# A change to a kernel

A Trainium2 kernel in raw Bass. Each change is traced through the code before it is run; then its result is given, and at the end why.

## The inputs

From the reference program:

~~~python
kernel_name = 'mk_gps_d1_gnn_r8_2c2934'
~~~

The reference program's inputs, by name, type and shape:

~~~text
x: float32 [1250, 1024]
src: int32 [40000]
dst: int32 [40000]
edge_type_8: int32 [40000]
L0_gnn_weight: float32 [8, 1024, 1024]
L0_gnn_root: float32 [1024, 1024]
L0_gnn_bias: float32 [1024]
L0_gnn_w_gate: float32 [2048, 1024]
L0_gnn_b_gate: float32 [1024]
L0_mix_Wq: float32 [1024, 1024]
L0_mix_Wk: float32 [1024, 1024]
L0_mix_Wv: float32 [1024, 1024]
L0_mix_Wg: float32 [1024, 1024]
L0_mix_bg: float32 [1024]
L0_mix_Wo: float32 [1024, 1024]
L0_ffn_W_f: float32 [1024, 2048]
L0_ffn_b_f: float32 [1024]
L0_ffn_W_i: float32 [1024, 2048]
L0_ffn_b_i: float32 [1024]
L0_ffn_W_o: float32 [1024, 2048]
L0_ffn_b_o: float32 [1024]
L0_ffn_W_c: float32 [1024, 2048]
L0_ffn_b_c: float32 [1024]
~~~

## The kernel

This version passes the check below. Parts that the changes do not touch are left out, as marked.

~~~python
from contextlib import ExitStack
import concourse.bass as bass
from concourse import mybir
F32 = mybir.dt.float32
F32R = mybir.dt.float32r
BF16 = mybir.dt.bfloat16
I16 = mybir.dt.int16
I32 = mybir.dt.int32
ALU = mybir.AluOpType
ACT = mybir.ActivationFunctionType
AX = mybir.AxisListType
N = 1250
D = 1024
E = 40000
R = 8
T = 10
K = D // 128
H = 512
# ... lines 19 to 29 left out
COLS_OF = [40, 23, 21, 19, 18, 17, 16, 15, 14, 12]
# ... lines 31 to 34 left out
HALF_R = R // 2
RING = 5
XS = 4
U_AT = [0, 4096, 8192, 12288, 18432, 22528, 26624, 38912, 43008, 47104]
U_SEMS, TH_SEMS = 6, 4
# ... lines 40 to 48 left out
Y_, R_, V_, K_, X_, G_, Q_, O_, C_, I_, T_, F_ = range(12)
# ... lines 50 to 67 left out
FINAL = UNITS - 1
# ... lines 69 to 76 stand in the diff
    return min(128, N - t * 128)
# ... lines 78 to 82 left out
    return sum(in_res(p) and KIND[p] in STORED for p in range(q % 3, q + 1, 3))
# ... lines 84 to 86 left out
def step_tick(j):
    h = STEPS[j][0]
    n = COLS + 2 * T * h
    return K * SUMS_FROM[h] + (j - COLS * h) * (K * (SUMS_TO[h] - SUMS_FROM[h])) // n
STEP_AT = {}
for _j in range(len(STEPS)):
# ... lines 93 to 101 stand in the diff
    return (size + 31) // 32 * 32
class Tally:
    def __init__(self, sem):
        self.sem, self.n = sem, 0
# ... lines 106 to 108 left out
    def wait(self, engine):
        engine.wait_ge(self.sem, self.n)
def build(nc, x, src, dst, edge_type, weight, root, bias, w_gate, b_gate, Wq, Wk, Wv, Wg, bg, Wo,
          W_iT, b_i, W_oT, b_o, W_cT, b_c, out):
    with ExitStack() as ctx:
        def sem(name):
            return ctx.enter_context(nc.semaphore(name))
# ... lines 116 to 121 stand in the diff
        ua_d = dram("ua_d", [N, D])
        v_d = dram("v_d", [N, D])
        zx_d = dram("zx_d", [N, D])
        g_d = dram("g_d", [N, D])
        u_d = dram("u_d", [T * 128, D])
        th_d = dram("th_d", [N, D])
        base_d = dram("base_d", [N, D])
        x1_d = dram("x1_d", [N, D])
# ... lines 130 to 134 left out
        def rows(t):
            return slice(t * 128, t * 128 + width(t))
        def half(h):
            return slice(h * H, (h + 1) * H)
        top = [up(nc.sbuf_base)]
        def at(offset, name, shape, dt=F32):
            return nc.alloc_sbuf_tensor_at(name, shape, dt, offset=offset)
        def put(name, shape, dt=F32):
# ... lines 143 to 148 left out
        ident = put("ident", [128, 128])
        iota = put("iota", [128, 128])
        stats = put("stats", [128, 16])
# ... lines 152 to 158 left out
        res = put("res", [128, 3, H])
# ... lines 160 to 165 stand in the diff
        M = top[0]
        end = nc.sbuf_usable_end
        xr = at(M, "xr", [128, XS, D])
        xnb = at(M + 16384, "xnb", [128, XS, D])
# ... lines 170 to 175 left out
        samples = at(e_at + 8992, "samples", [128, EC // RUN])
# ... lines 177 to 182 stand in the diff
        cnt = at(M + 44704, "cnt", [128, 2, T])
# ... lines 184 to 225 left out
        og = at(M, "og", [128, T, D])
        part = at(M + 40960, "part", [128, 2, 4, 128])
        rden = at(M + 45056, "rden", [128, 2, 4, 2])
        assert M + 49472 <= end
        cring = at(M, "cring", [128, 3, 3, H])
        A = at(M + 18432, "A", [128, T, H])
# ... lines 232 to 237 stand in the diff
        agg = ctx.enter_context(nc.psum_tensor("agg", [128, 2, H], F32))
        tp = ctx.enter_context(nc.psum_tensor("tp", [128, 2, H], F32))
        misc = ctx.enter_context(nc.psum_tensor("misc", [128, H], F32))
        def turned_rows(w):
            return tp[:, :, :].rearrange("p h (b n) -> p (h b) n", n=128)[:, :, 0:w]
        w_raw = [sem(f"w_raw{i}") for i in range(2 * GRAN)]
        w_hi, w_lo, prod = sem("w_hi"), sem("w_lo"), sem("prod")
# ... lines 245 to 248 left out
        x_in = [sem(f"x_in{i}") for i in range(XS)]
        xn_st = [sem(f"xn_st{i}") for i in range(XS)]
# ... lines 251 to 256 stand in the diff
        key_made, key_st, keys_in, ranked, held_made, tabled = (
# ... lines 258 to 265 left out
        x_rows = [sem(f"x_rows{h}") for h in range(2)]
# ... lines 267 to 276 left out
        num_done, num_out, gated, o_turned, o_hi, o_lo = (
            sem(n) for n in ("num_done", "num_out", "gated", "o_turned", "o_hi", "o_lo"))
        xs_in = [sem(f"xs_in{i}") for i in range(2)]
        tx_in = [sem(f"tx_in{i}") for i in range(2)]
        th_st = [sem(f"th_st{i}") for i in range(TH_SEMS)]
        u_in = [sem(f"u_in{i}") for i in range(U_SEMS)]
        th_tanh, th_made, u_turned, u_hi, u_lo = (
            sem(n) for n in ("th_tanh", "th_made", "u_turned", "u_hi", "u_lo"))
        c_in = [sem(f"c_in{i}") for i in range(3)]
        p_made, x1_made, x1_st, ln2_var, ln2_root, ln2_ready, ln2_done, x1_turned, x1_hi, x1_lo = (
# ... lines 287 to 293 stand in the diff
                 C_: w_gate[0:D, :], I_: W_iT, T_: W_cT, F_: W_oT}[kind]
            return a[:, half(h)]
# ... lines 296 to 305 left out
        def split_beside(q):
            if q < 20:
                return {17: range(8, 9), 18: range(9, 11), 19: range(11, 12)}.get(q, range(0))
            s, i = UNIT[q]
            n = GRAN * (s + 1) + i // 2 - 1
# ... lines 311 to 316 stand in the diff
            if KIND[q] in BY_ACT:
                engine.wait_ge(evac_a, BY_ACT_TO[q])
            else:
                engine.wait_ge(evac_v, BY_DVE_TO[q])
# ... lines 321 to 327 stand in the diff
        def free_res(engine, q):
            p = max((p for p in range(q % 3, q, 3) if in_res(p)), default=None)
            if p is None:
                return
            if KIND[p] in STORED:
                wait_stored(engine, p)
            if KIND[p] == K_:
                s, t = UNIT[p]
                engine.wait_ge(kv_done, T * STAGE[s][2] + t + 1)
            if KIND[p] == Q_:
                engine.wait_ge(num_done, att_index(p) + 1)
            if KIND[p] == C_:
                engine.wait_ge(ln2_done, 2 * (UNIT[p][1] + 1))
        def turn_at(kind, h, ahead, q):
# ... lines 342 to 354 stand in the diff
        @block.sync
        def _(sp):
            def load_w(n):
                s, g = divmod(n, GRAN)
                if s >= 2:
                    sp.wait_ge(prod, LAST[s - 2] + 1)
                sp.dma_start(granule(Wraw, n), source_of(s)[g * 256:(g + 1) * 256, :].rearrange("(b p) n -> p b n", p=128)
# ... lines 362 to 367 stand in the diff
                    wait_evicted(sp, LAST[BIASED[n - 2]])
                if STAGE[s][0] == I_ and n < 8:
                    for o in (place(O_, 1, T - 2), place(O_, 1, T - 1)):
# ... lines 371 to 374 left out
            def store_unit(q):
# ... lines 376 to 387 left out
                if kind == Y_:
                    first_row = r % HALF_R * N + i * 128
                    to = y_d[r // HALF_R][first_row:first_row + width(i), half(h)]
# ... lines 391 to 440 left out
            def load_g(h, g):
                for t in group_tiles(g):
                    wait_stored(sp, place(G_, h, t))
                sp.dma_start(og[:, 3 * g:3 * g + 3, half(h)], g_d[g * 384:g * 384 + 384, half(h)]
                             .rearrange("(t p) n -> p t n", p=128)).then_inc(g_in[3 * h + g], 16)
# ... lines 446 to 451 stand in the diff
                    wait_evicted(sp, place(O_, (n - 2) // T, (n - 2) % T))
                else:
                    wait_evicted(sp, LAST[stage_of(G_, 1)])
                sp.dma_start(bias_sb[0:width(t), t % 2, :], xs_d[rows(t), half(h)]).then_inc(xs_in[t % 2], 16)
            def load_tx(t):
                if t < 2:
# ... lines 458 to 474 stand in the diff
                    sp.wait_ge(x1_made, n - 2)
# ... lines 476 to 480 left out
                wait_stored(sp, place(O_, h, t))
                for i, a in enumerate((th_d, zx_d, base_d)):
                    sp.dma_start(cring[0:width(t), n % 3, i, :], a[rows(t), half(h)]).then_inc(c_in[n % 3], 16)
# ... lines 484 to 489 stand in the diff
                    sp.wait_ge(out_made, n - 2)
                else:
                    sp.wait_ge(x1_made, 2 * T)
                if h == 1:
# ... lines 494 to 500 stand in the diff
                sp.sem_inc(x_done, 16)
# ... lines 502 to 537 left out
            sp.dma_start(raw_edges[1:EP, 3, :], dst[EC - 1:E - 1].rearrange("(p c) -> p c", p=EP - 1)
# ... lines 539 to 558 stand in the diff
                    if i == 2 and s + 1 in BIASED:
# ... lines 560 to 585 left out
                    if q == place(Q_, 1, 10):
                        load_xs(0, 0)
                    if q == place(Q_, 1, 11):
# ... lines 589 to 607 stand in the diff
                            load_tx(t + 2)
                    for h2 in range(2):
                        for t in range(T):
                            if q == place(C_, h2, t) - 1:
                                load_c(T * h2 + t)
                            if q == place(F_, h2, t) - 1:
                                load_f(T * h2 + t)
                if q:
# ... lines 616 to 621 stand in the diff
            for i in range(3):
                sp.wait_ge(res_st[i], 16 * (max(stores_to(q) for q in range(i, UNITS, 3)) + (i == FINAL % 3)))
            sp.wait_ge(x1_st, 16 * T)
            for i in range(XS):
                sp.wait_ge(xn_st[i], 16 * x_tiles(i))
                sp.wait_ge(xs_st[i], 16 * x_tiles(i))
            for t in range(T):
# ... lines 629 to 650 stand in the diff
                nc.tensor.matmul(misc[:, 0:2], ones_all[:, :], bad[:, 6:8], start=True, stop=True).then_inc(bad_mm, 1)
# ... lines 652 to 668 left out
            def read_out(q):
# ... lines 670 to 673 left out
                elif a >= 2:
                    pe.wait_ge(num_out, reads_to(a - 2))
                wait_evicted(pe, q)
                for j, t in enumerate(group_tiles(g)):
# ... lines 678 to 707 stand in the diff
                if q and k == 6 and KIND[q - 1] == K_:
# ... lines 709 to 720 stand in the diff
# ... lines 721 to 733 left out
            for q in range(UNITS):
# ... lines 735 to 738 left out
                for k in range(K):
# ... lines 740 to 761 left out
                    elif q != FINAL:
                        to = acc[0:width(i), q % 3, :]
# ... lines 764 to 769 left out
                for e, c in enumerate(FINAL_PARTS):
# ... lines 771 to 775 left out
                    mm.then_inc(prod, 1)
        @block.scalar
        def _(act):
            def hi_w(n):
                s, g = divmod(n, GRAN)
                act.wait_ge(w_raw[n % (2 * GRAN)], 16 * (n // (2 * GRAN) + 1))
# ... lines 782 to 790 stand in the diff
                free_res(act, q)
                act.wait_ge(prod, q + 1)
                nc.scalar.copy(res[0:width(i), q % 3, :], acc[0:width(i), q % 3, :]).then_inc(evac_a, 1)
            def exponent(q):
# ... lines 795 to 800 left out
                act.wait_ge(prod, q + 1)
                nc.scalar.activation(a, p, ACT.Relu, scale=-1.0).then_inc(neg, 1)
                act.wait_ge(neg, T * h + i + 1 if kind == K_ else 2 * T + 12 * h + i + 1)
# ... lines 804 to 811 stand in the diff
                nc.scalar.activation(sc[:, 0:1], sc[:, 2:3], ACT.Sqrt).then_inc(ln2_root, 1)
            def normalize_x1(t):
                act.wait_ge(ln2_ready, t + 1)
                if t == 0:
                    act.wait_ge(x1_st, 16 * T)
                if t >= 2:
                    act.wait_ge(x1_turned, t - 1)
                else:
                    wait_th_stored(act, 7)
                w, scale = width(t), x1_scale[0:width(t), t % 2, :]
                for to, of in ((lnb[0:w, t % 2, :], res[0:w, place(C_, 1, t) % 3, :]), (A[0:w, t, :], A[0:w, t, :])):
                    nc.scalar.activation(to, of, ACT.Identity, bias=scale[:, 3:4], scale=scale[:, 1:2]
                                         ).then_inc(ln2_done, 1)
# ... lines 825 to 867 left out
            for q in range(UNITS + 1):
                if q == place(Q_, 0, 0):
                    general_sums()
                for k in range(K):
# ... lines 872 to 880 left out
                    if q and k == 4 and KIND[q - 1] == T_:
                        cell_tanh(q - 1)
                    if q == UNITS:
                        continue
# ... lines 885 to 909 stand in the diff
            def chain(instruction):
                step.inc(instruction)
                step.wait(dve)
            def lo_w(n):
# ... lines 914 to 923 stand in the diff
                for h in range(2):
                    step.inc(nc.vector.bn_stats(stats[0:w, 6 * h:6 * h + 6], xr[0:w, t % XS, half(h)]))
# ... lines 926 to 932 left out
                chain(nc.vector.tensor_scalar(work, work, -0.5, 1.5, ALU.mult, ALU.add))
                chain(nc.vector.tensor_tensor(y, y, work, ALU.mult))
# ... lines 935 to 944 stand in the diff
# ... lines 945 to 1080 left out
            def final_evict():
                for e, c in enumerate(FINAL_PARTS):
# ... lines 1083 to 1085 left out
                    dve.wait_ge(prod, FINAL + 1 + e)
                    w = width(T - 1)
                    nc.vector.tensor_tensor(res[0:w, FINAL % 3, c], final_sums(e),
                                            bias_sb[0:w, (len(BIASED) - 1) % 2, c], ALU.add).then_inc(evac_v, 1)
# ... lines 1090 to 1096 stand in the diff
                    chain(nc.vector.tensor_tensor(a, a, A[0:w, T - 1, c], ALU.mult))
                    nc.vector.tensor_tensor(a, a, fx[0:w, (2 * T - 1) % 3, c], ALU.add).then_inc(out_made, 1)
# ... lines 1099 to 1250 left out
            def scale_x1(t):
                sc = x1_scale[0:width(t), t % 2, :]
                dve.wait_ge(ln2_root, t + 1)
                chain(nc.vector.reciprocal(sc[:, 1:2], sc[:, 0:1]))
                chain(nc.vector.scalar_tensor_tensor(sc[:, 6:7], sc[:, 1:2], sc[:, 2:3], sc[:, 1:2], ALU.mult, ALU.mult))
                chain(nc.vector.tensor_scalar(sc[:, 6:7], sc[:, 6:7], -0.5, 1.5, ALU.mult, ALU.add))
                chain(nc.vector.tensor_tensor(sc[:, 1:2], sc[:, 1:2], sc[:, 6:7], ALU.mult))
                nc.vector.scalar_tensor_tensor(sc[:, 3:4], sc[:, 4:5], -1.0, sc[:, 1:2], ALU.mult, ALU.mult
                                               ).then_inc(ln2_ready, 1)
            def make_cell(q):
# ... lines 1261 to 1264 left out
                nc.vector.tensor_tensor(a, a, res[0:width(t), q % 3, :], ALU.mult).then_inc(cell, 1)
            def make_out(q):
                s, t = UNIT[q]
                n, w = T * STAGE[s][2] + t, width(t)
                a = res[0:w, q % 3, :]
# ... lines 1270 to 1276 stand in the diff
                half_k = slice(4 * h, 4 * h + 4)
                nc.vector.tensor_tensor(aTlo[:, half_k, rows(0)], turned_rows(128)[:, half_k, :],
                                        aThi[:, half_k, rows(0)].bitcast(F32), ALU.subtract).then_inc(x_lo, 1)
# ... lines 1280 to 1288 left out
            for q in range(UNITS + 1):
                for k in range(K):
# ... lines 1291 to 1298 left out
                    if q and k == 2:
# ... lines 1300 to 1306 left out
                        elif kind == F_:
# ... lines 1308 to 1317 stand in the diff
                        count_below(2 * (q - 23) + k // 6)
# ... lines 1319 to 1352 left out
                    if k == 4:
                        for n in split_beside(q):
# ... lines 1355 to 1366 stand in the diff
                        attend(q - 1)
        @block.gpsimd
        def _(pool):
            step = Tally(pool_step)
# ... lines 1371 to 1380 stand in the diff
                chain(nc.gpsimd.tensor_copy(tmp[0:EP, :], raw_edges[0:EP, 2, :]))
                step.inc(nc.gpsimd.tensor_scalar(code[0:EP, :], code[0:EP, :], float(CODES), None, ALU.mult))
# ... lines 1383 to 1397 left out
            def gather(j):
# ... lines 1399 to 1401 left out
                if c < COLS_OF[t]:
                    a, index, top = y_d[h], edge[:, h, COL0[t] + c, 0:1], HALF_R * N
# ... lines 1404 to 1412 left out
            def general_sums():
                pool.wait_ge(meta_done, 1)
                general = pool.value_load(meta[0:1, 0:1], min_val=0, max_val=1)
                with pool.If(general > 0):
                    pool.wait_ge(xc_st, 16)
                    with pool.Fori(0, T * EC) as i:
# ... lines 1419 to 1423 left out
                        for h in range(2):
# ... lines 1425 to 1427 left out
                            pool.indirect_dma_start(
                                x_raw[0:EP, :].bitcast(F32), None, y_d[h],
                                bass.IndirectOffsetOnAxis(ap=x_idx[0:EP, 2 * h:2 * h + 1], axis=0),
                                bounds_check=HALF_R * N - 1, oob_is_err=False).then_inc(x_rows[h], 16)
# ... lines 1432 to 1434 left out
            step.wait(pool)
# ... lines 1436 to 1442 stand in the diff
                                    allow_small_or_imprecise_dtypes=True))
# ... lines 1444 to 1453 left out
            nc.gpsimd.iota(odd_places[:, :], pattern=[[2, 2 * RUN]], base=1, channel_multiplier=0,
# ... lines 1455 to 1463 stand in the diff
                pool.wait_ge(xs_st[i], 16 * x_tiles(i))
# ... lines 1465 to 1498 left out
            for a in range(24):
                h, i = divmod(a, 12)
                g, pair = i // 4, 4 * h + i % 4
                pool.wait_ge(num_out, reads_to(a))
                pool.wait_ge(g_in[3 * h + g], 16 * (2 if g == 2 else 1))
                for w, t, n in ((128, 3 * g, slice(0, 3)), (width(T - 1), T - 1, slice(3, 4)))[0:2 if g == 2 else 1]:
                    o = og[0:w, t:t + n.stop - n.start, pair * 128:(pair + 1) * 128]
# ... lines 1506 to 1514 stand in the diff
                pool.wait_ge(c_in[n % 3], 48 * (n // 3 + 1))
                chain(nc.gpsimd.tensor_tensor(c[:, 1, :], c[:, 1, :], c[:, 0, :], ALU.mult))
                nc.gpsimd.tensor_tensor(c[:, 2, :], c[:, 2, :], c[:, 1, :], ALU.add).then_inc(p_made, 1)
def kernel(**inputs):
# ... lines 1519 to 1521 left out
    names = ["x", "src", "dst", "edge_type_8", "L0_gnn_weight", "L0_gnn_root", "L0_gnn_bias", "L0_gnn_w_gate",
# ... lines 1523 to 1534 stand in the diff
    args.append(nc.dram_tensor("out_x", [N, D], F32, kind="ExternalOutput").ap())
# ... lines 1536 to 1538 left out
~~~

## The check

Each version is built for the chip and then run in the instruction-level simulator with its race detector on. The run must end, and the outputs must be finite and agree with the reference within bounds. A version can fail by a data race, a semaphore race, a deadlock, NaN or inf, wrong values, a read of memory that it has not written, or a refusal by the build. The simulator fills memory that was never written with NaN and refuses most reads of bytes that still belong to an earlier tile.

## Change 1, to the kernel above

~~~diff
--- before.py
+++ after.py
@@ -69,8 +69,13 @@
 FINAL_PARTS = (slice(0, H // 2), slice(H // 2, H))
 BY_ACT_TO = [sum(k in BY_ACT for k in KIND[:q + 1]) for q in range(UNITS)]
 BY_DVE_TO = [sum(k not in BY_ACT for k in KIND[:q + 1]) for q in range(UNITS)]
-LN_AT = {1: 2, 2: 3, 4: 4, 6: 5, 7: 6, 8: 7, 9: 8, 10: 9}
-TURN_AT = {1: 1, 3: 2, 5: 3, 7: 4, 8: 5, 9: 6, 10: 7, 11: 8, 12: 9}
+LN_AT = {1: 2, 2: 3, 5: 4, 6: 5, 7: 6, 8: 7, 10: 8, 11: 9}
+TURN_AT = {1: 1, 3: 2, 5: 3, 7: 4, 8: 5, 9: 6, 10: 7, 12: 8, 13: 9}
+TURNED_BY_PE = 3
+QUARTER = D // 4
+TAIL = N - 32
+XS_AT = {4: (0,), 5: (1, 2, 3), 6: (4,), 7: (5,), 8: (6,), 9: (7,), 11: (8,), 12: (9,)}
+NEXT_X_AT = {5: (0,), 6: (1, 2, 3), 8: (4,), 9: (5,)}
 def place(kind, h, i, r=0):
     return POS[stage_of(kind, h, r), i]
 def width(t):
@@ -93,9 +98,10 @@
     STEP_AT.setdefault(step_tick(_j), []).append(_j)
 def group_tiles(g):
     return range(3 * g, T if g == 2 else 3 * g + 3)
-TURN_O_AT = {place(Q_, 1, 6 + t): t for t in range(3)}
-TURN_O_AT |= {place(Q_, 1, 10): 3, place(Q_, 1, 11): 4, place(O_, 0, 0): 5}
-TURN_O_AT |= {place(O_, 0, t - 4): t for t in range(6, T)}
+TURN_O_AT = {place(Q_, 1, 7 + t): t for t in range(3)}
+TURN_O_AT |= {place(Q_, 1, 11): 3, place(O_, 0, 0): 4, place(O_, 0, 1): 5}
+TURN_O_AT |= {place(O_, 0, t - 3): t for t in range(6, T)}
+STORE_O_AT = {place(Q_, 1, 6): 0, place(Q_, 1, 10): 1, place(O_, 0, 2): 2}
 def reads_to(a):
     return a + 1 + sum(m // 4 % 3 == 2 for m in range(a + 1))
 def up(size):
@@ -116,6 +122,8 @@
         def dram(name, shape, dt=F32):
             return nc.dram_tensor(name, shape, dt).ap()
         xn_d = dram("xn_d", [N, D])
+        o_d = dram("o_d", [N, D])
+        x1n_d = dram("x1n_d", [N, D])
         xs_d = dram("xs_d", [N, D])
         y_d = [dram(f"y_d{h}", [HALF_R * N, D]) for h in range(2)]
         ur_d = dram("ur_d", [N, D])
@@ -160,6 +168,7 @@
         bias_sb = put("bias_sb", [128, 2, H])
         aThi = put("aThi", [128, K, N], F32R)
         aTlo = put("aTlo", [128, K, N], F32R)
+        aTraw = at(top[0] - up(4 * K * N), "aTraw", [128, K, N])
         Whi = put("Whi", [128, 2, K, H], F32R)
         Wlo = put("Wlo", [128, 2, K, H], F32R)
         Wraw = at(top[0] - 8 * K * H, "Wraw", [128, 2, K, H])
@@ -177,6 +186,8 @@
         odd_places = at(e_at + 9024, "odd_places", [128, 2 * RUN])
         next_places = at(e_at + 9536, "next_places", [128, 2 * RUN])
         assert e_at + 10048 <= M + 44512
+        zx = at(M + 45312, "zx", [128, 2, D])
+        assert M + 53504 <= end
         nodes = at(M + 44512, "nodes", [128, T], I32)
         node_code = at(M + 44576, "node_code", [128, T])
         turned_key = at(M + 44640, "turned_key", [128, T])
@@ -232,6 +243,7 @@
         tx = at(M + 30720, "tx", [128, 2, D])
         uio = [at(M + o, f"uio{t}", [128, D]) for t, o in enumerate(U_AT)]
         lnb = at(M + 38912, "lnb", [128, 2, H])
+        zx1 = at(M + 43008, "zx1", [128, 2, D])
         fx = at(M, "fx", [128, 3, H])
         assert M + 51200 <= end
         acc = ctx.enter_context(nc.psum_tensor("acc", [128, 3, H], F32))
@@ -251,6 +263,10 @@
         xs_st = [sem(f"xs_st{i}") for i in range(XS)]
         ln_var, ln_root, ln_done, xs_made, x_turned, x_hi, x_lo = (
             sem(n) for n in ("ln_var", "ln_root", "ln_done", "xs_made", "x_turned", "x_hi", "x_lo"))
+        z_in = [sem(f"z_in{i}") for i in range(2)]
+        z_turned = sem("z_turned")
+        rows_st = sem("rows_st")
+        o_in = sem("o_in")
         edges_in, edges_made, tail_made, codes_st, samples_in = (
             sem(n) for n in ("edges_in", "edges_made", "tail_made", "codes_st", "samples_in"))
         place_const, run_made, runs_in = sem("place_const"), sem("run_made"), sem("runs_in")
@@ -287,7 +303,6 @@
             sem(n) for n in ("p_made", "x1_made", "x1_st", "ln2_var", "ln2_root", "ln2_ready", "ln2_done",
                              "x1_turned", "x1_hi", "x1_lo"))
         gate_act, cell, cell_th, out_made = (sem(n) for n in ("gate_act", "cell", "cell_th", "out_made"))
-        f_in = [sem(f"f_in{i}") for i in range(3)]
         def source_of(s):
             kind, r, h = STAGE[s]
             a = {Y_: weight[r], R_: root, V_: Wv, K_: Wk, X_: w_gate[D:2 * D, :], G_: Wg, Q_: Wq, O_: Wo,
@@ -311,6 +326,14 @@
             return range(n, n + 1) if s + 1 < STAGES and i in (2, 4, 6, 8) else range(0)
         def with_halves(t):
             return t + 2
+        def quarter_transfers(t):
+            return 8 if t == T - 1 else 4
+        def quarters_in(t, places):
+            return 16 * sum(quarter_transfers(p) for p in range(t % places, t + 1, places))
+        def x_quarters_in(t):
+            return 16 * sum(quarter_transfers(p) for p in range(t, TURNED_BY_PE - 1, -2))
+        def blocks(a):
+            return a.rearrange("(m n) f -> n m f", n=32)
         def x_tiles(i):
             return len(range(i, T, XS))
         def wait_evicted(engine, q):
@@ -321,7 +344,7 @@
         def wait_stored(engine, q):
             engine.wait_ge(res_st[q % 3], 16 * stores_to(q))
         def wait_th_stored(engine, t):
-            engine.wait_ge(th_st[t % TH_SEMS], 16 * (t // TH_SEMS + 1))
+            engine.wait_ge(th_st[t % TH_SEMS], quarters_in(t, TH_SEMS))
         def att_index(q):
             s, i = UNIT[q]
             return STAGE[s][2] * 12 + i
@@ -342,13 +365,17 @@
             t = q - ahead - place(kind, h, 0)
             return t if 0 <= t < T else None
         def u_turn(q):
-            return turn_at(O_, 1, 2, q)
+            return turn_at(O_, 1, 3, q)
+        def x1_norm(q):
+            return turn_at(C_, 1, 1, q)
         def x1_turn(q):
-            return turn_at(C_, 1, 3, q)
+            return turn_at(C_, 1, 4, q)
         def read_bank(a, j):
             return agg[:, a % 2, j * 130:(j + 1) * 130] if j < 3 else misc[:, a % 2 * 130:a % 2 * 130 + 130]
         def final_sums(e):
             return (agg[:, 0, :] if e else acc[:, FINAL % 3, :])[0:width(T - 1), 0:H // 2]
+        def f_count(n):
+            return 48 * len(range(n % 3, 2 * T, 3)) + 16 * (n // 3 + 1)
         def gate_count(q):
             return sum(k in (G_, I_, T_, F_) for k in KIND[:q + 1])
         block = ctx.enter_context(nc.Block())
@@ -362,6 +389,23 @@
                              ).then_inc(w_raw[n % (2 * GRAN)], 16)
             def load_x(t):
                 sp.dma_start(xr[0:width(t), t % XS, :], x[rows(t), :]).then_inc(x_in[t % XS], 16)
+            def load_quarters(to, of, t, done):
+                for a in range(4):
+                    part = to[32 * a:32 * a + 32, :].rearrange("p (m f) -> p m f", f=QUARTER)
+                    cols = slice(a * QUARTER, (a + 1) * QUARTER)
+                    if t < T - 1:
+                        sp.dma_start(part, blocks(of[rows(t), cols])).then_inc(done, 16)
+                    else:
+                        sp.dma_start(part[:, 0:3, :], blocks(of[t * 128:t * 128 + 96, cols])).then_inc(done, 16)
+                        sp.dma_start(part[:, 3, :], of[TAIL:N, cols]).then_inc(done, 16)
+            def load_z(t):
+                sp.wait_ge(xn_st[t % XS], 16 * (t // XS + 1))
+                if t >= TURNED_BY_PE + 2:
+                    sp.wait_ge(z_turned, t - TURNED_BY_PE - 1)
+                else:
+                    sp.wait_ge(x_turned, with_halves(t - 2))
+                    sp.wait_ge(xs_made, t - 1)
+                load_quarters(zx[:, t % 2, :], xn_d, t, z_in[t % 2])
             def load_bias(n):
                 s = BIASED[n]
                 if n >= 2:
@@ -446,6 +490,18 @@
                 if g == 2:
                     sp.dma_start(og[0:width(T - 1), T - 1, half(h)], g_d[rows(T - 1), half(h)]
                                  ).then_inc(g_in[3 * h + g], 16)
+            def store_o(g):
+                sp.wait_ge(gated, reads_to(12 + 4 * g + 3))
+                sp.dma_start(o_d[g * 384:g * 384 + 384, :].rearrange("(t p) n -> p t n", p=128), og[:, 3 * g:3 * g + 3, :]
+                             ).then_inc(rows_st, 16)
+                if g == 2:
+                    sp.dma_start(o_d[rows(T - 1), :], og[0:width(T - 1), T - 1, :]).then_inc(rows_st, 16)
+            def load_o(g):
+                sp.wait_ge(rows_st, 16 * (4 if g == 2 else g + 1))
+                if g:
+                    sp.wait_ge(o_turned, 3 * g)
+                for t in group_tiles(g):
+                    load_quarters(og[:, t, :], o_d, t, o_in)
             def load_xs(h, t):
                 n = T * h + t
                 if n >= 2:
@@ -458,17 +514,27 @@
                     sp.wait_ge(o_lo, T)
                 else:
                     sp.wait_ge(th_made, t - 1)
-                sp.dma_start(tx[0:width(t), t % 2, :], xn_d[rows(t), :]).then_inc(tx_in[t % 2], 16)
+                load_quarters(tx[:, t % 2, :], xn_d, t, tx_in[t % 2])
             def store_th(t):
                 sp.wait_ge(th_made, t + 1)
                 if t >= TH_SEMS:
                     wait_th_stored(sp, t - TH_SEMS)
-                sp.dma_start(th_d[rows(t), :], uio[t][0:width(t), :]).then_inc(th_st[t % TH_SEMS], 16)
+                done = th_st[t % TH_SEMS]
+                for a in range(4):
+                    part = uio[t][32 * a:32 * a + 32, :].rearrange("p (m f) -> p m f", f=QUARTER)
+                    cols = slice(a * QUARTER, (a + 1) * QUARTER)
+                    if t < T - 1:
+                        sp.dma_start(blocks(th_d[rows(t), cols]), part).then_inc(done, 16)
+                    else:
+                        sp.dma_start(blocks(th_d[t * 128:t * 128 + 96, cols]), part[:, 0:3, :]).then_inc(done, 16)
+                        rest = N - t * 128 - 96
+                        sp.dma_start(th_d[N - rest:N, cols],
+                                     uio[t][32 * a + 32 - rest:32 * a + 32, 3 * QUARTER:4 * QUARTER]).then_inc(done, 16)
             def load_u(t):
                 sp.wait_ge(o_lo, T)
                 if t >= U_SEMS:
                     sp.wait_ge(u_turned, t - U_SEMS + 1)
-                sp.dma_start(uio[t][0:width(t), :], u_d[rows(t), :]).then_inc(u_in[t % U_SEMS], 16)
+                load_quarters(uio[t], u_d, t, u_in[t % U_SEMS])
             def load_c(n):
                 h, t = divmod(n, T)
                 if n >= 3:
@@ -484,6 +550,17 @@
             def store_x1(t):
                 sp.wait_ge(x1_made, t + 1)
                 sp.dma_start(x1_d[rows(t), half(0)], A[0:width(t), t, :]).then_inc(x1_st, 16)
+            def store_x1n(t):
+                sp.wait_ge(ln2_done, 2 * (t + 1))
+                sp.dma_start(x1n_d[rows(t), half(0)], A[0:width(t), t, :]).then_inc(rows_st, 16)
+                sp.dma_start(x1n_d[rows(t), half(1)], lnb[0:width(t), t % 2, :]).then_inc(rows_st, 16)
+            def load_x1n(t):
+                sp.wait_ge(rows_st, 16 * 4 + 32 * (t + 1))
+                if t < 2:
+                    wait_th_stored(sp, 8 + t)
+                else:
+                    sp.wait_ge(x1_turned, t - 1)
+                load_quarters(zx1[:, t % 2, :], x1n_d, t, z_in[t % 2])
             def load_f(n):
                 h, t = divmod(n, T)
                 if n >= 3:
@@ -494,7 +571,7 @@
                     wait_stored(sp, place(C_, 1, t))
                 elif t == 0:
                     sp.wait_ge(x1_st, 16 * T)
-                sp.dma_start(fx[0:width(t), n % 3, :], x1_d[rows(t), half(h)]).then_inc(f_in[n % 3], 16)
+                sp.dma_start(fx[0:width(t), n % 3, :], x1_d[rows(t), half(h)]).then_inc(c_in[n % 3], 16)
             def general_sums():
                 for i in range(2):
                     sp.wait_ge(u_st[i], 16 * (T // 2))
@@ -539,20 +616,29 @@
                          ).then_inc(edges_in, 16)
             sp.dma_start(raw_edges[0:1, 3, 1:EC], dst[0:EC - 1].rearrange("(p c) -> p c", p=1)).then_inc(edges_in, 16)
             sp.dma_start(raw_edges[0:1, 3, 0:1], dst[0:1].rearrange("(p c) -> p c", p=1)).then_inc(edges_in, 16)
-            def x_rows(t):
-                sp.wait_ge(ln_done, with_halves(t))
+            def store_xn(t):
+                if t < TURNED_BY_PE:
+                    sp.wait_ge(xs_made, t + 1)
+                else:
+                    sp.wait_ge(ln_done, with_halves(t))
                 sp.dma_start(xn_d[rows(t), :], xnb[0:width(t), t % XS, :]).then_inc(xn_st[t % XS], 16)
+            def store_xs(t):
                 sp.wait_ge(xs_made, t + 1)
                 sp.dma_start(xs_d[rows(t), :], xr[0:width(t), t % XS, :]).then_inc(xs_st[t % XS], 16)
             def next_x(t):
                 sp.wait_ge(xs_st[t % XS], 16 * (t // XS + 1))
                 load_x(t + XS)
-            x_rows(0)
             for q in range(UNITS + 1):
-                if q in TURN_AT:
-                    x_rows(TURN_AT[q])
-                if q in LN_AT and 2 <= LN_AT[q] < T - XS + 2:
-                    next_x(LN_AT[q] - 2)
+                if LN_AT.get(q - 2, 0) >= TURNED_BY_PE:
+                    load_z(LN_AT[q - 2])
+                if LN_AT.get(q - 1, 0) >= TURNED_BY_PE:
+                    store_xn(LN_AT[q - 1])
+                for t in XS_AT.get(q, ()):
+                    if t < TURNED_BY_PE:
+                        store_xn(t)
+                    store_xs(t)
+                for t in NEXT_X_AT.get(q, ()):
+                    next_x(t)
                 if q < UNITS:
                     s, i = UNIT[q]
                     kind, _, h = STAGE[s]
@@ -589,19 +675,23 @@
                         load_xs(0, 1)
                     if kind == O_ and h * T + i >= 2:
                         load_xs(h, i)
-                    if q == place(O_, 0, 7):
+                    if q in STORE_O_AT:
+                        store_o(STORE_O_AT[q])
+                    if q - 1 in STORE_O_AT:
+                        load_o(STORE_O_AT[q - 1])
+                    if q == place(O_, 0, 8):
                         load_u(0)
                         load_u(1)
                         load_tx(0)
-                    if q == place(O_, 0, 8):
+                    if q == place(O_, 0, 9):
                         load_u(2)
                         load_tx(1)
-                    t = q - place(O_, 0, 6)
+                    t = q - place(O_, 0, 7)
                     if 3 <= t < U_SEMS:
                         load_u(t)
                     if U_SEMS <= t - 2 < T:
                         load_u(t - 2)
-                    t = q - place(O_, 1, 4)
+                    t = q - place(O_, 1, 5)
                     if 0 <= t < T:
                         store_th(t)
                         if t + 2 < T:
@@ -616,6 +706,10 @@
                     store_unit(q - 1)
                     if KIND[q - 1] == C_ and STAGE[UNIT[q - 1][0]][2] == 0:
                         store_x1(UNIT[q - 1][1])
+                if x1_norm(q - 2) is not None:
+                    store_x1n(x1_norm(q - 2))
+                if x1_norm(q - 3) is not None:
+                    load_x1n(x1_norm(q - 3))
                 if q < UNITS:
                     for n in load_beside(q):
                         load_w(n)
@@ -629,22 +723,22 @@
                 wait_th_stored(sp, t)
         @block.tensor
         def _(pe):
-            def turn_rows(parts, w):
-                for k in range(K):
-                    tr = nc.tensor.transpose(tp[:, k // 4, (k % 4) * 128:(k % 4) * 128 + w], parts(k), ident[0:w, 0:w])
-                return tr
+            def turn_step(t, j):
+                return nc.tensor.transpose(tp[:, j // 4, (j % 4) * 128:(j % 4) * 128 + 128],
+                                           zx[:, t % 2, j * 128:(j + 1) * 128], ident[:, :])
             def turn_x(t):
                 if t == 0:
                     for h in range(2):
                         pe.wait_ge(ln_done, h + 1)
-                        for k in range(4 * h, 4 * h + 4):
-                            tr = nc.tensor.transpose(tp[:, h, (k % 4) * 128:(k % 4) * 128 + 128],
-                                                     xnb[:, 0, k * 128:(k + 1) * 128], ident[:, :])
+                        for j in range(4 * h, 4 * h + 4):
+                            tr = turn_step(0, j)
                         tr.then_inc(x_turned, 1)
                     return
                 pe.wait_ge(ln_done, with_halves(t))
                 pe.wait_ge(x_lo, with_halves(t - 1))
-                turn_rows(lambda k: xnb[0:width(t), t % XS, k * 128:(k + 1) * 128], width(t)).then_inc(x_turned, 1)
+                for j in range(K):
+                    tr = turn_step(t, j)
+                tr.then_inc(x_turned, 1)
             def any_bad():
                 pe.wait_ge(const, 3)
                 pe.wait_ge(bad_made, 1)
@@ -678,30 +772,10 @@
                     mm = nc.tensor.matmul(read_bank(a, j)[0:width(t), :], res[:, q % 3, j * 128:j * 128 + width(t)],
                                           kv[:, pair, :], start=True, stop=True)
                 mm.then_inc(num_done, 1)
-            def turn_o(t):
-                pe.wait_ge(gated, reads_to(12 + 4 * min(t // 3, 2) + 3))
-                if t:
-                    pe.wait_ge(o_lo, t)
-                turn_rows(lambda k: og[0:width(t), t, k * 128:(k + 1) * 128], width(t)).then_inc(o_turned, 1)
-            def turn_u(t):
-                pe.wait_ge(u_in[t % U_SEMS], 16 * (t // U_SEMS + 1))
-                if t:
-                    pe.wait_ge(u_lo, t)
-                else:
-                    pe.wait_ge(o_lo, T)
-                turn_rows(lambda k: uio[t][0:width(t), k * 128:(k + 1) * 128], width(t)).then_inc(u_turned, 1)
-            def turn_x1(t):
-                pe.wait_ge(ln2_done, 2 * (t + 1))
-                if t:
-                    pe.wait_ge(x1_lo, t)
-                else:
-                    pe.wait_ge(u_lo, T)
-                turn_rows(lambda k: A[0:width(t), t, k * 128:(k + 1) * 128] if k < 4 else
-                          lnb[0:width(t), t % 2, (k - 4) * 128:(k - 3) * 128], width(t)).then_inc(x1_turned, 1)
             def beside(q, k):
                 s, i = UNIT[q]
                 kind, _, h = STAGE[s]
-                if q in TURN_AT and k == 2:
+                if TURN_AT.get(q, T) < TURNED_BY_PE and k == 2:
                     turn_x(TURN_AT[q])
                 if q == 79 and k == 2:
                     any_bad()
@@ -709,12 +783,6 @@
                     kv_tile(STAGE[UNIT[q - 1][0]][2], UNIT[q - 1][1])
                 if q and k == 5 and KIND[q - 1] == Q_:
                     read_out(q - 1)
-                if k == 2 and q in TURN_O_AT:
-                    turn_o(TURN_O_AT[q])
-                if k == 2 and u_turn(q) is not None:
-                    turn_u(u_turn(q))
-                if k == 2 and x1_turn(q) is not None:
-                    turn_x1(x1_turn(q))
             def general_sums():
                 general = pe.value_load(meta[0:1, 0:1], min_val=0, max_val=1)
                 with pe.If(general > 0):
@@ -782,9 +850,15 @@
                 if s >= 2 and g == 0:
                     act.wait_ge(prod, LAST[s - 2] + 1)
                 nc.scalar.copy(granule(Whi, n), granule(Wraw, n)).then_inc(w_hi, 1)
+            def hi_x(t):
+                if t < TURNED_BY_PE:
+                    act.wait_ge(x_turned, with_halves(t))
+                    nc.scalar.copy(aThi[:, :, rows(t)], turned_rows(width(t))).then_inc(x_hi, 1)
+                else:
+                    hi_turned(t, z_turned, t - TURNED_BY_PE + 1, x_hi)
             def hi_turned(t, turned, count, done):
                 act.wait_ge(turned, count)
-                nc.scalar.copy(aThi[:, :, rows(t)], turned_rows(width(t))).then_inc(done, 1)
+                nc.scalar.copy(aThi[:, :, rows(t)], aTraw[:, :, rows(t)]).then_inc(done, 1)
             def evict(q):
                 s, i = UNIT[q]
                 kind, _, h = STAGE[s]
@@ -804,8 +878,7 @@
                 nc.scalar.activation(a, a, ACT.Exp, scale=-1.0).then_inc(expd, 1)
             def tanh_u(t):
                 act.wait_ge(u_turned, t + 1)
-                a = uio[t][0:width(t), :]
-                nc.scalar.activation(a, a, ACT.Tanh).then_inc(th_tanh, 1)
+                nc.scalar.activation(uio[t][:, :], uio[t][:, :], ACT.Tanh).then_inc(th_tanh, 1)
             def root_x1(t):
                 act.wait_ge(ln2_var, t + 1)
                 sc = x1_scale[0:width(t), t % 2, :]
@@ -885,25 +958,21 @@
                     if k == (5 if q == 1 else 1) and q in LN_AT:
                         root_x(LN_AT[q])
                     if k == 3 and q in TURN_AT:
-                        hi_turned(TURN_AT[q], x_turned, with_halves(TURN_AT[q]), x_hi)
+                        hi_x(TURN_AT[q])
                     if k == 3:
                         for n in split_beside(q):
                             hi_w(n)
                     if k == 4 and q in TURN_O_AT:
-                        t = TURN_O_AT[q]
-                        act.wait_ge(prod, place(Q_, 1, 4 * min(t // 3, 2) + 3) + 1)
-                        hi_turned(t, o_turned, t + 1, o_hi)
+                        hi_turned(TURN_O_AT[q], o_turned, TURN_O_AT[q] + 1, o_hi)
                     if k == 4 and u_turn(q) is not None:
-                        act.wait_ge(prod, place(O_, 1, u_turn(q)) + 1)
                         hi_turned(u_turn(q), u_turned, u_turn(q) + 1, u_hi)
                         tanh_u(u_turn(q))
                     if k == 4 and x1_turn(q) is not None:
-                        act.wait_ge(prod, place(C_, 1, x1_turn(q)) + 1)
                         hi_turned(x1_turn(q), x1_turned, x1_turn(q) + 1, x1_hi)
-                    if k == 1 and x1_turn(q + 2) is not None:
-                        root_x1(x1_turn(q + 2))
-                    if k == 6 and x1_turn(q + 2) is not None:
-                        normalize_x1(x1_turn(q + 2))
+                    if k == 1 and x1_norm(q) is not None:
+                        root_x1(x1_norm(q))
+                    if k == 6 and x1_norm(q) is not None:
+                        normalize_x1(x1_norm(q))
         @block.vector
         def _(dve):
             step = Tally(dve_step)
@@ -914,10 +983,50 @@
                 dve.wait_ge(w_hi, n + 1)
                 nc.vector.tensor_tensor(granule(Wlo, n), granule(Wraw, n), granule(Whi, n).bitcast(F32),
                                         ALU.subtract).then_inc(w_lo, 1)
+            def by_quarters(a):
+                return a.rearrange("p (a j f) -> p j a f", a=4, f=32)
+            def by_steps(a):
+                return a.rearrange("p (j a f) -> p j a f", a=4, f=32)
+            def lo_x(t):
+                if t < TURNED_BY_PE:
+                    dve.wait_ge(x_hi, with_halves(t))
+                    nc.vector.tensor_tensor(aTlo[:, :, rows(t)], turned_rows(width(t)), aThi[:, :, rows(t)].bitcast(F32),
+                                            ALU.subtract).then_inc(x_lo, 1)
+                else:
+                    lo_turned(t, x_hi, with_halves(t), x_lo)
             def lo_turned(t, hi, count, done):
                 dve.wait_ge(hi, count)
-                nc.vector.tensor_tensor(aTlo[:, :, rows(t)], turned_rows(width(t)), aThi[:, :, rows(t)].bitcast(F32),
+                nc.vector.tensor_tensor(aTlo[:, :, rows(t)], aTraw[:, :, rows(t)], aThi[:, :, rows(t)].bitcast(F32),
                                         ALU.subtract).then_inc(done, 1)
+            def turn_quarters(of, t, done):
+                of = of.rearrange("p (m j f) -> p j m f", m=4, f=32)
+                if t < T - 1:
+                    nc.vector.transpose(aTraw[:, :, rows(t)], of).then_inc(done, 1)
+                else:
+                    chain(nc.vector.transpose(aTraw[:, :, t * 128:t * 128 + 96], of[:, :, 0:3, :]))
+                    nc.vector.transpose(aTraw[:, :, TAIL:N], of[:, :, 3, :]).then_inc(done, 1)
+            def turn_x(t):
+                dve.wait_ge(z_in[t % 2], x_quarters_in(t))
+                turn_quarters(zx[:, t % 2, :], t, z_turned)
+            def turn_o(t):
+                g = min(t // 3, 2)
+                dve.wait_ge(o_in, 16 * sum(quarter_transfers(p) for p in range(group_tiles(g).stop)))
+                dve.wait_ge(prod, place(Q_, 1, 4 * g + 3) + 1)
+                turn_quarters(og[:, t, :], t, o_turned)
+            def turn_u(t):
+                dve.wait_ge(u_in[t % U_SEMS], quarters_in(t, U_SEMS))
+                dve.wait_ge(prod, place(O_, 1, t) + 1)
+                turn_quarters(uio[t], t, u_turned)
+            def turn_x1(t):
+                dve.wait_ge(z_in[t % 2], x_quarters_in(T - 2 + t % 2) + quarters_in(t, 2))
+                dve.wait_ge(prod, place(C_, 1, t) + 1)
+                turn_quarters(zx1[:, t % 2, :], t, x1_turned)
+            def rows_sum(t):
+                dve.wait_ge(ln_done, with_halves(t))
+                if t < TURNED_BY_PE:
+                    chain(nc.vector.tensor_copy(by_quarters(xnb[:, t, :]), by_steps(zx[:, t % 2, :])))
+                a = xr[0:width(t), t % XS, :]
+                nc.vector.tensor_tensor(a, a, xnb[0:width(t), t % XS, :], ALU.add).then_inc(xs_made, 1)
             def ln_x(t):
                 w = width(t)
                 dve.wait_ge(x_in[t % XS], 16 * (t // XS + 1))
@@ -935,10 +1044,16 @@
                 if t >= XS:
                     dve.wait_ge(xn_st[t % XS], 16 * (t // XS))
                     dve.wait_ge(xs_made, t - XS + 1)
-                    dve.wait_ge(x_turned, with_halves(t - XS))
-                for part in ((half(0), half(1)) if t == 0 else (slice(0, D),)):
-                    nc.vector.tensor_scalar(xnb[0:w, t % XS, part], xr[0:w, t % XS, part], stats[0:w, 12:13], y,
+                if t >= TURNED_BY_PE:
+                    nc.vector.tensor_scalar(xnb[0:w, t % XS, :], xr[0:w, t % XS, :], stats[0:w, 12:13], y,
                                             ALU.subtract, ALU.mult).then_inc(ln_done, 1)
+                    return
+                if t == 2:
+                    dve.wait_ge(x_turned, 2)
+                    dve.wait_ge(xs_made, 1)
+                for j in ((slice(0, 4), slice(4, 8)) if t == 0 else (slice(0, 8),)):
+                    nc.vector.tensor_scalar(by_steps(zx[:, t % 2, :])[:, j, :, :], by_quarters(xr[:, t, :])[:, j, :, :],
+                                            stats[:, 12:13], y, ALU.subtract, ALU.mult).then_inc(ln_done, 1)
             def edge_order():
                 dve.wait_ge(edges_in, 96)
                 step.inc(nc.vector.memset(bad[:, :], 0.0))
@@ -1090,7 +1205,7 @@
             def final_out():
                 w = width(T - 1)
                 dve.wait_ge(cell_th, 2 * T)
-                dve.wait_ge(f_in[(2 * T - 1) % 3], 16 * ((2 * T - 1) // 3 + 1))
+                dve.wait_ge(c_in[(2 * T - 1) % 3], f_count(2 * T - 1))
                 for e, c in enumerate(FINAL_PARTS):
                     a = res[0:w, FINAL % 3, c]
                     dve.wait_ge(gate_act, gate_count(FINAL) + e)
@@ -1270,7 +1385,7 @@
                 dve.wait_ge(gate_act, gate_count(q))
                 dve.wait_ge(cell_th, n + 1)
                 chain(nc.vector.tensor_tensor(a, a, A[0:w, t, :], ALU.mult))
-                dve.wait_ge(f_in[n % 3], 16 * (n // 3 + 1))
+                dve.wait_ge(c_in[n % 3], f_count(n))
                 nc.vector.tensor_tensor(a, a, fx[0:w, n % 3, :], ALU.add).then_inc(out_made, 1)
             def lo_first(h):
                 dve.wait_ge(x_hi, h + 1)
@@ -1308,10 +1423,19 @@
                             make_out(q - 1)
                     if q == UNITS:
                         continue
+                    if k == 2 and TURNED_BY_PE <= TURN_AT.get(q, 0):
+                        turn_x(TURN_AT[q])
                     if k == 4 and q in TURN_AT:
-                        lo_turned(TURN_AT[q], x_hi, with_halves(TURN_AT[q]), x_lo)
-                    if k == (4 if q == 1 else 0) and q in LN_AT:
+                        lo_x(TURN_AT[q])
+                    if k == 4 and q == 1:
+                        rows_sum(0)
+                    if k == (4 if q in (1, 8, 10) else 0) and q in LN_AT:
                         ln_x(LN_AT[q])
+                        if q >= 3:
+                            rows_sum(LN_AT[q])
+                    if k == 4 and q == 3:
+                        for t in range(1, 4):
+                            rows_sum(t)
                     if q == 17 and k == 6:
                         edge_order()
                     if 23 <= q < 28 and k in (2, 6):
@@ -1355,12 +1479,18 @@
                             lo_w(n)
                     if q == place(Q_, 0, 0) and k == 0:
                         general_sums()
+                    if k == 3 and q in TURN_O_AT:
+                        turn_o(TURN_O_AT[q])
                     if k == 5 and q in TURN_O_AT:
                         lo_turned(TURN_O_AT[q], o_hi, TURN_O_AT[q] + 1, o_lo)
+                    if k == 3 and u_turn(q) is not None:
+                        turn_u(u_turn(q))
                     if k == 5 and u_turn(q) is not None:
                         lo_turned(u_turn(q), u_hi, u_turn(q) + 1, u_lo)
-                    if k == 3 and x1_turn(q + 2) is not None:
-                        scale_x1(x1_turn(q + 2))
+                    if k == 3 and x1_turn(q) is not None:
+                        turn_x1(x1_turn(q))
+                    if k == 3 and x1_norm(q) is not None:
+                        scale_x1(x1_norm(q))
                     if k == 5 and x1_turn(q) is not None:
                         lo_turned(x1_turn(q), x1_hi, x1_turn(q) + 1, x1_lo)
                     if k == 7 and q and KIND[q - 1] == Q_:
@@ -1371,10 +1501,6 @@
             def chain(instruction):
                 step.inc(instruction)
                 step.wait(pool)
-            def rows_sum(t):
-                pool.wait_ge(ln_done, with_halves(t))
-                a = xr[0:width(t), t % XS, :]
-                nc.gpsimd.tensor_tensor(a, a, xnb[0:width(t), t % XS, :], ALU.add).then_inc(xs_made, 1)
             def edge_codes():
                 pool.wait_ge(edges_in, 96)
                 step.inc(nc.gpsimd.tensor_copy(code[0:EP, :], raw_edges[0:EP, 1, :]))
@@ -1436,7 +1562,6 @@
             nc.gpsimd.affine_select(out=ident[:, :], in_=ident[:, :], pattern=[[-1, 128]], base=0,
                                     channel_multiplier=1, compare_op=ALU.not_equal, fill=1.0).then_inc(const, 1)
             pool.wait_ge(w_lo, 2 * GRAN)
-            rows_sum(0)
             for t in range(T):
                 step.inc(nc.gpsimd.memset(caps[:, t:t + 1], float(COLS_OF[t])))
             step.inc(nc.gpsimd.iota(keybase[:, :], pattern=[[EP, T]], base=0, channel_multiplier=0,
@@ -1455,9 +1580,6 @@
                            allow_small_or_imprecise_dtypes=True).then_inc(place_const, 1)
             nc.gpsimd.iota(next_places[:, :], pattern=[[1, 2 * RUN]], base=1, channel_multiplier=0,
                            allow_small_or_imprecise_dtypes=True).then_inc(place_const, 1)
-            rows_sum(1)
-            for t in range(2, T):
-                rows_sum(t)
             pool.wait_ge(codes_st, 48)
             for i in range(XS):
                 pool.wait_ge(xn_st[i], 16 * x_tiles(i))
@@ -1506,9 +1628,8 @@
                     nc.gpsimd.tensor_tensor(o, o, part[0:w, a % 2, n, :], ALU.mult).then_inc(gated, 1)
             for t in range(T):
                 pool.wait_ge(th_tanh, t + 1)
-                pool.wait_ge(tx_in[t % 2], 16 * (t // 2 + 1))
-                a = uio[t][0:width(t), :]
-                nc.gpsimd.tensor_tensor(a, a, tx[0:width(t), t % 2, :], ALU.subtract).then_inc(th_made, 1)
+                pool.wait_ge(tx_in[t % 2], quarters_in(t, 2))
+                nc.gpsimd.tensor_tensor(uio[t][:, :], uio[t][:, :], tx[:, t % 2, :], ALU.subtract).then_inc(th_made, 1)
             for n in range(2 * T):
                 t = n % T
                 c = cring[0:width(t), n % 3, :, :]
@@ -1523,12 +1644,16 @@
              "L0_gnn_b_gate", "L0_mix_Wq", "L0_mix_Wk", "L0_mix_Wv", "L0_mix_Wg", "L0_mix_bg", "L0_mix_Wo",
              "L0_ffn_W_i", "L0_ffn_b_i", "L0_ffn_W_o", "L0_ffn_b_o", "L0_ffn_W_c", "L0_ffn_b_c"]
     turned = ("L0_ffn_W_i", "L0_ffn_W_o", "L0_ffn_W_c")
+    weights = ("L0_gnn_weight", "L0_gnn_root", "L0_gnn_w_gate", "L0_mix_Wq", "L0_mix_Wk", "L0_mix_Wv", "L0_mix_Wg",
+               "L0_mix_Wo") + turned
     nc = bacc.Bacc("TRN2", target_bir_lowering=False, num_devices=1)
     arrays, args = {}, []
     for name in names:
         a = np.asarray(inputs[name])
         if name in turned:
             a = a[:, D:2 * D].T
+        if name in weights:
+            a = a.reshape(-1, 4, K, 32, D).swapaxes(1, 2).reshape(a.shape)
         a = np.ascontiguousarray(a)
         arrays[f"in_{name}"] = a
         args.append(nc.dram_tensor(f"in_{name}", a.shape, mybir.dt.from_np(a.dtype), kind="ExternalInput").ap())
~~~

### Trace

1. Hunks in order.
- Constants: new `LN_AT`, `TURN_AT`, `TURNED_BY_PE=3`, `TAIL=1218`, `XS_AT`, `NEXT_X_AT`, `TURN_O_AT`, `STORE_O_AT`.
- DRAM `o_d`, `x1n_d`. SBUF `aTraw` over `aTlo`, `zx` at M+45312, `zx1` at M+43008.
- Semaphores `z_in[2]`, `z_turned`, `rows_st`, `o_in` are new; `f_in` is replaced by `c_in` with `f_count`.
- Helpers `quarters_in`, `x_quarters_in`, `blocks`; turn offsets for u and x1 move.
- SP: `load_quarters`, `load_z`, `store_o`, `load_o`, quartered `load_tx`/`store_th`/`load_u`, `store_x1n`, `load_x1n`, and a new order of x stores.
- PE: o, u, x1 transposes are removed; x tiles 0 to 2 stay.
- ACT: hi copies read `aTraw`. DVE: 32×32 transposes, `rows_sum` moved from Pool. Pool: full-tile u arithmetic. Host: weight rows permuted.

2. Layout. Tile row 32m+n, feature a·256+j·32+f is loaded to partition 32a+n, free (m, j, f). The block transpose puts it at partition 32a+f, `aTraw[:, j, 32m+n]`. The host reshape `(-1, 4, K, 32, D).swapaxes(1, 2)` orders weight rows as (j, a, f), so k-tile j, partition 32a+f holds the same feature. For tiles 0 to 2, `by_steps` of `zx` takes (j, a, f) from `by_quarters` of `xr`, and PE turns 128-wide step j. These agree.

3. Last tile. Width is 98. The first transfer takes rows 1152..1247 into m=0..2, the second rows 1218..1249 into m=3. The transposes write columns 1152..1247 and then 1218..1249, the first chained before the second. All 1250 columns are covered. `store_th` has rest=2, partitions 32a+30..32a+31 of quarter 3, which are rows 1248 and 1249. Correct, with no unwritten bytes read.

4. Space. `zx` ends at M+45312+8192=M+53504, asserted; `cnt` ends at M+44704+80=M+44784, below it. `zx1` ends at M+51200, already asserted. It covers `uio` 8 and 9 (43008 and 47104), and `load_x1n` for t<2 has `wait_th_stored(sp, 8 + t)`. `lnb` at 38912 is `uio` 7, closed by `wait_th_stored(act, 7)`. The exact value of `end` is left out; zx reaches 53504 against the earlier asserted 51200, so the build limit stays unseen.

5. Could the x pipeline block? `store_xn(3)` is at q=3, `load_z(3)` at q=4 wants `x_turned` 3 and `xs_made` 2; DVE makes rows 1 to 3 at q=3, k=4. `next_x(0)` at q=5 follows `store_xs(0)` at q=4, and `ln_x(4)` runs at q=5. `load_z(4)` is at q=7 with DVE turning it at q=7; `load_z(9)` and `turn_x(9)` are both at q=13. `load_z(5)` wants `z_turned` 1, from q=5. No cycle. Slot reuse of `zx`: `ln_x(2)` waits `x_turned` 2, both halves of tile 0.

6. z_in counts. t=3: 64; t=5: 128; t=9: 16·(4+4+4+8)=320. Each reload of a slot waits for the previous turn, which waited for its full count. For x1 the base is 192 (even) or 320 (odd) plus `quarters_in(t, 2)`. These waits are sound.

7. c_in shared with f. The first f load waits `x1_made` 2T, after every c load was consumed. n=0: seven c loads give 336, plus 16 = 352. Later f loads wait `out_made`, so a slot has one f transfer in flight. Closed.

8. o_in. Group 0 is 12 transfers, 192; group 1 is loaded only after `sp.wait_ge(o_turned, 3 * g)`, and those turns had waited for 192. Group 2 ends at 16·(24+12+4+... ) by the same sum. That last sum needs correcting: tiles 0 to 8 give 36 transfers and tile 9 gives 8, so 704, matching the formula. Each wait takes everything in flight.

9. rows_st in the o phase. `store_o(0)` at Q6, `load_o(0)` at Q7 waits 16; `store_o(1)` at Q10, `load_o(1)` at Q11 waits 32; `store_o(2)` at O2 issues two, `load_o(2)` waits 64. Every store is confirmed before the next is issued.

10. rows_st in the x1 phase. Let P be `place(C_, 1, 0)`. `x1_norm(q)` is q−1−P. SP runs
`if x1_norm(q - 2) is not None: store_x1n(...)` and then `if x1_norm(q - 3) is not None: load_x1n(...)`.
At q=P+3 it issues `store_x1n(0)`: two DMAs, taking rows_st from 64 toward 96. No load follows. At q=P+4 it first issues `store_x1n(1)`, toward 128, and only then `load_x1n(0)`, whose wait is 16·4+32·1=96.
Is store 0 confirmed before store 1 is issued? `store_x1n(1)` waits only `ln2_done` 4. `normalize_x1(1)` waits `ln2_ready`, and, for t<2, `wait_th_stored(act, 7)`; neither follows from store 0 landing. Thus four DMAs add to one semaphore with 64 increments possible and only 32 needed.

11. Does the common SP queue order them? The Trainium skill's DMA page says that completion is not FIFO per issuing engine, that each DMA posts up to 16 separate increments, and that two in flight on one semaphore can pass a wait before the earlier one landed. So 96 can be met by increments of store 1 while part of store 0 is outstanding. A middle trip repeats it: q=P+8 issues store 5 and then waits 64+160=224 for load 4, with 256 reachable. The last trip, load 9 at q=P+13, has nothing later in flight. The total there is 384.

12. Consequences. `load_quarters(zx1..., x1n_d, t, ...)` would read `x1n_d` rows not yet ordered, and `lnb` reuse by `normalize_x1(2)`, through `x1_turned`, rests on the same wait. The first fault is the ambiguous wait itself.

13. Could an earlier deadlock hide it? `normalize_x1(2)` at P+3, k=6 wants `x1_turned` 1, given by DVE at P+4, k=3. That needs `load_x1n(0)` at P+4, which needs `ln2_done` 4 from ACT at P+2. The product of P+3 needs accumulator slot P, evicted already. No cycle appears in the printed lines.

14. Weighing. Layout, tails, slot reuse and the other counts hold. The wait in `load_x1n(0)` on `rows_st` can be met by increments of `store_x1n(0)` and `store_x1n(1)`. It is structural in program order, not dependent on a rare path. The data race on `x1n_d` follows from it. The forecast is a semaphore race.

Verdict before the run: it fails with a semaphore race (chance of passing: 12 in 100).

### Result

The version deadlocked.

~~~text
DeadlockException: Deadlock detected!
simulate(): machine quiescent with 51 timeline(s) still parked — deadlock:
  core 0 I-12245: parked on SemWait { wait: SyncWait { sync_type: semaphore, id: 132, ant_name: Some("ln_var"), wait_mode: sem_ge_imm, wait_value: Some(8), wait_reg: None }, receive_overhead_ns: 8 }
  core 0 I-13877: parked on SemWait { wait: SyncWait { sync_type: semaphore, id: 137, ant_name: Some("x_hi"), wait_mode: sem_ge_imm, wait_value: Some(7), wait_reg: None }, receive_overhead_ns: 7 }
  core 0 I-17858: parked on SemWait { wait: SyncWait { sync_type: semaphore, id: 147, ant_name: Some("codes_st"), wait_mode: sem_ge_imm, wait_value: Some(48), wait_reg: None }, receive_overhead_ns: 8 }
[cut]
~~~

## Trying a fix

The printed part of the message, which is cut, parks ScalarE on `ln_var` >= 8 and VectorE on `x_hi` >= 7. `root_x(7)` runs at q=8, k=1. The change put `ln_x(7)` at k=4, behind `lo_x(5)`, which waits for `hi_x(5)`, ScalarE's k=3 work. ScalarE needs the eighth variance first, so the two wait on each other. The new `4 if q in (1, 8, 10)` set this off: ScalarE kept `5 if q == 1`. At q=10, tiles 8 and 7 repeat it. The `codes_st` wait likely follows. The repair puts `root_x` after `hi_x` at both units; moving ScalarE keeps VectorE's chosen order. Steps 10 and 11 hold too: `load_x1n(t)` must wait before `store_x1n(t + 1)` is issued, so the two calls swap.

~~~diff
--- before.py
+++ after.py
@@ -707,8 +707,8 @@
                     if KIND[q - 1] == C_ and STAGE[UNIT[q - 1][0]][2] == 0:
                         store_x1(UNIT[q - 1][1])
+                if x1_norm(q - 3) is not None:
+                    load_x1n(x1_norm(q - 3))
                 if x1_norm(q - 2) is not None:
                     store_x1n(x1_norm(q - 2))
-                if x1_norm(q - 3) is not None:
-                    load_x1n(x1_norm(q - 3))
                 if q < UNITS:
                     for n in load_beside(q):
@@ -956,5 +956,5 @@
                     if q == UNITS:
                         continue
-                    if k == (5 if q == 1 else 1) and q in LN_AT:
+                    if k == (5 if q in (1, 8, 10) else 1) and q in LN_AT:
                         root_x(LN_AT[q])
                     if k == 3 and q in TURN_AT:
~~~

At q=8 and q=10 ScalarE now serves `hi_x` before `root_x`, as VectorE asks, so both waits can be met. With the swap, `load_x1n(0)` waits for 96 when exactly 96 has been issued, and each later load likewise takes everything in flight. Its `x1_turned` wait names a turn two units back, so no new cycle shows. The risk is a later fault that the early deadlock hid, in the transposes or in left-out lines. Chance of passing: 72 in 100.

The patched version deadlocked.

~~~text
DeadlockException: Deadlock detected!
simulate(): machine quiescent with 7 timeline(s) still parked — deadlock:
  Core 0: DVE waits for PL, PL waits for ACT, ACT waits for DVE.
  The program has branches, so an instruction said to be still to come may never run.
  Core 0: DVE is stuck at I-16979 (EventSemaphore, just before kernel.py:1354): p_made (Sem242) is 0 and must be >= 1. PL I-19876 (TensorTensor, kernel.py:1638) would add 1, but comes 5 instructions after I-19868, where PL is stuck; 19 more instructions would add to it.
  Core 0: PL is stuck at I-19868 (EventSemaphore, just before kernel.py:1632): th_tanh (Sem234) is 8 and must be >= 9. ACT I-13381 (Activation, kernel.py:881) would add 1, but comes 1 instruction after I-13379, where ACT is stuck; 1 more instruction would add to it.
[cut]
~~~

### A second try, on top of the first

The first deadlock is gone; another that it hid now shows. VectorE waits for `p_made` >= 1, the first C_ tile's sum. Pool stands at `th_tanh` 8, needs 9, and makes no sum before all ten `th_made`. ScalarE stands before `tanh_u(8)`; its semaphore is in the cut part, likely `u_turned` 9. With offset 3, `turn_u(8)` and `turn_u(9)` fall at places 11 and 12, k=3, counted from `place(O_, 1, 0)`; VectorE likely meets the wait at place 11 by k=2. The change moved these turns from PE onto the waiting engine. Offset 2 and a turn at k=7 one unit earlier put `turn_u(9)` at place 10. `load_tx(9)`, at place 12, would block Pool behind `store_x1(0)`, so `store_th` returns to `place(O_, 1, 4)`.

~~~diff
--- before.py
+++ after.py
@@ -366,5 +366,5 @@
             return t if 0 <= t < T else None
         def u_turn(q):
-            return turn_at(O_, 1, 3, q)
+            return turn_at(O_, 1, 2, q)
         def x1_norm(q):
             return turn_at(C_, 1, 1, q)
@@ -692,5 +692,5 @@
                     if U_SEMS <= t - 2 < T:
                         load_u(t - 2)
-                    t = q - place(O_, 1, 5)
+                    t = q - place(O_, 1, 4)
                     if 0 <= t < T:
                         store_th(t)
@@ -1484,6 +1484,6 @@
                     if k == 5 and q in TURN_O_AT:
                         lo_turned(TURN_O_AT[q], o_hi, TURN_O_AT[q] + 1, o_lo)
-                    if k == 3 and u_turn(q) is not None:
-                        turn_u(u_turn(q))
+                    if k == 7 and u_turn(q + 1) is not None:
+                        turn_u(u_turn(q + 1))
                     if k == 5 and u_turn(q) is not None:
                         lo_turned(u_turn(q), u_hi, u_turn(q) + 1, u_lo)
~~~

All ten u tiles are turned before VectorE can wait for the first sum. ScalarE and `store_th` get back the units they had before the change. `turn_u(9)` at place 10 needs the product of place 9 and the load issued at place 8, both earlier. `lo_turned` of the preceding tile, at k=5, stays ahead of each turn. The remaining risk is the x1 phase, not yet reached, where `normalize_x1` waits for later turns, and left-out lines. Chance of passing: 66 in 100.

The patched version passed the check.

The pass confirms that both wait cycles are gone; the patched version was not run on a chip. It cures the faults and keeps the move of the turns to VectorE, but each u turn loses slack after its load. The unit and slot of the `p_made` wait rested on left-out lines. Neither the `rows_st` swap nor the `store_th` move was tested alone. Returning `ln_x` to k=0 at q=8 and q=10 is another possible place for the first cure.

## Why change 1 failed

Each engine runs its stream in order, so a wait holds back every increment that its engine issues later. That comes from the code; the Trainium skill's PSUM page calls the ScalarE and VectorE queues strict FIFO, so a chip would hang too.

- In the x phase, `ln_x` at q=8 and q=10 ran at k=0 before change 1, ahead of both engines' waits.
- In the u phase, PE made the turns, with offset 2 at k=2. PE could serve the last turn while VectorE stood at its wait for Pool. The `u_lo` count that PE needed came from VectorE's k=5 one unit earlier. Once VectorE makes the turns, all ten have to precede its first wait for a sum, because Pool finishes its ten subtractions before it makes any sum.

The `rows_st` wait has a separate rule. An increment that a wait does not count is safe when ordered after that wait, or after the increments that it counted. Those of `store_x1n(t + 1)` were ordered after neither.

The trace in hindsight. Step 5 went wrong. It asked "Could the x pipeline block?" and closed with "No cycle", after following events almost only by q; the one k it named was DVE's k=4 at q=3. It did not order ACT and DVE against each other by k within one unit, nor set the unchanged ACT line `k == (5 if q == 1 else 1)` beside the new DVE line.

Step 13 looked for an earlier deadlock only in the x1 phase. The second deadlock lay between, in the u phase. Step 1 had noted both that the turn offsets move and that PE loses the u transposes, but no step asked what VectorE waits for before the last of those turns.

The `rows_st` counts in steps 10 and 11 hold on recount: 96 wanted and 128 reachable, then 224 and 256. No run isolated that fault: the first deadlock came before it, and the first try already swapped the two calls. Step 14 ranked it first, although a stop in the x phase comes far earlier.

To carry over. When a change moves a producer to a later slot of an unrolled schedule, or onto another engine, list for those units every wait and increment of the engines involved in issue order. Check that no wait of the producer's engine, direct or through a third engine, needs an increment that now stands behind it.
